# A change to a kernel

A Trainium2 kernel in raw Bass. Each change is traced through the code before it is run; then its result is given, and at the end why.

## The inputs

From the reference program:

~~~python
kernel_name = 'mk_sandwich_d4_jaxref_r4_51ba25'
~~~

The reference program's inputs, by name, type and shape:

~~~text
L0_attn_x: float32 [4, 1024, 256]
L0_attn_w_q: float32 [256, 256]
L0_attn_w_k: float32 [256, 256]
L0_attn_w_v: float32 [256, 256]
L0_attn_w_o: float32 [256, 256]
L0_ffn_W: float32 [256, 256]
L0_ffn_b: float32 [256]
L0_ffn_lora_down: float32 [4, 100]
L0_ffn_lora_up: float32 [50, 4]
L0_ffn_down_aux: float32 [100, 256]
L0_ffn_up_aux: float32 [256, 50]
L1_attn_Wq: float32 [256, 256]
L1_attn_bq: float32 [256]
L1_attn_Wk: float32 [256, 32]
L1_attn_bk: float32 [32]
L1_attn_Wv: float32 [256, 32]
L1_attn_bv: float32 [32]
L1_attn_Wo: float32 [256, 256]
L1_attn_bo: float32 [256]
L1_ffn_gate_w: float32 [256, 16]
L1_ffn_gate_b: float32 [16]
L1_ffn_shared_wg: float32 [256, 128]
L1_ffn_shared_wu: float32 [256, 128]
L1_ffn_shared_wd: float32 [128, 256]
L1_ffn_experts_wg: float32 [16, 256, 128]
L1_ffn_experts_wu: float32 [16, 256, 128]
L1_ffn_experts_wd: float32 [16, 128, 256]
L2_attn_in_proj_w: float32 [1024, 256]
L2_attn_conv_w: float32 [512, 1, 4]
L2_attn_conv_b: float32 [512]
L2_attn_x_proj_w: float32 [96, 512]
L2_attn_dt_proj_w: float32 [512, 64]
L2_attn_dt_proj_b: float32 [512]
L2_attn_A_log: float32 [512, 16]
L2_attn_D: float32 [512]
L2_attn_out_proj_w: float32 [256, 512]
L2_ffn_w1_w: float32 [1024, 256]
L2_ffn_w1_s: float32 [1024]
L2_ffn_w2_w: float32 [1024, 256]
L2_ffn_w2_s: float32 [1024]
L2_ffn_h1_w: float32 [1024, 1024]
L2_ffn_h1_s: float32 [1024]
L2_ffn_h2_w: float32 [1024, 1024]
L2_ffn_h2_s: float32 [1024]
L2_ffn_w3_w: float32 [256, 1024]
L2_ffn_w3_s: float32 [256]
L3_attn_Wq: float32 [256, 256]
L3_attn_Wk: float32 [256, 256]
L3_attn_Wv: float32 [256, 256]
L3_attn_Wo: float32 [256, 256]
L3_attn_rel_emb: float32 [32, 16]
L3_ffn_W1: float32 [1024, 256]
L3_ffn_b1: float32 [1024]
L3_ffn_W2: float32 [256, 1024]
L3_ffn_b2: float32 [256]
~~~

## The kernel

This version passes the check below. Parts that the changes do not touch are left out, as marked.

~~~python
from contextlib import ExitStack
import numpy as np
import concourse.bass as bass
from concourse import mybir
F32 = mybir.dt.float32
BF16 = mybir.dt.bfloat16
I32 = mybir.dt.int32
U32 = mybir.dt.uint32
ALU = mybir.AluOpType
ACT = mybir.ActivationFunctionType
AX = mybir.AxisListType.X
P = 128
BATCH, SEQ, D = 4, 1024, 256
TOKENS = BATCH * SEQ
TILES = TOKENS // P
KC = D // P
BT = 4
TB = BT * P
NB = TILES // BT
SEQ_TILES = SEQ // P
HEADS, HD = 16, 16
SPLIT = 6
STACK = SPLIT * HD
LN_EPS = 1e-5
def wait(eng, sem, value):
    if not isinstance(value, int) or value > 0:
        eng.wait_ge(sem, value)
# ... lines 28 to 45 left out
class Scope:
# ... lines 47 to 49 left out
    def sb(self, name, shape, dt=F32):
        return self.ctx.enter_context(self.nc.sbuf_tensor(f"{self.name}_{name}", shape, dt))
    def sem(self, name):
        self.sems.append(self.nc.alloc_semaphore(f"{self.name}_{name}"))
        return self.sems[-1]
    def release(self):
        for sem in self.sems:
# ... lines 57 to 88 left out
class PreNorm:
    def __init__(self, chip, s, source=None, turned=False):
        self.chip, self.nc, self.source, self.spread = chip, chip.nc, source, turned
        self.rows = s.sb("pre_rows", [P, BT, D])
# ... lines 93 to 95 left out
        self.turned = s.sem("turned")
# ... lines 97 to 103 left out
    def apply(self, v, n, rows_used=None):
        wait(v, self.turned, n)
# ... lines 106 to 116 left out
    def tensor(self, pe, n):
# ... lines 118 to 125 left out
        last.then_inc(self.turned, 1)
    def scalar(self, act, n, parity, used, count):
        wait(act, self.turned, n + 1)
        wait(act, used, count)
        self.nc.scalar.copy(self.xt[:, parity], self.chip.psum[:, 0:KC, :]).then_inc(self.xt_ready, 1)
class PostNorm:
# ... lines 132 to 138 left out
        self.rows = s.sb("post_rows", [P, BT, D])
        self.rows_ready = s.sem("post_rows_ready")
        self.added = s.sem("added")
    def vector(self, v, n, parity=0):
        self.statistics(v, parity)
        self.apply(v, n, parity)
    def statistics(self, v, parity=0):
        self.norm.statistics(v, lambda k: self.outs[parity][:, k, :])
    def apply(self, v, n, parity=0):
# ... lines 148 to 150 left out
    def gpsimd(self, g, n, x=None):
# ... lines 152 to 154 left out
        self.nc.gpsimd.tensor_tensor(x, x, self.rows[:], ALU.add).then_inc(self.added, 1)
# ... lines 156 to 159 left out
        loaded, cleared = s.sem("loaded"), s.sem("cleared")
# ... lines 161 to 184 left out
def projection(chip, name, weight, bias=None, source=None, lora=None, turned=False):
    nc = chip.nc
    with ExitStack() as ctx:
# ... lines 188 to 191 left out
        loaded, weight_ready = s.sem("loaded"), s.sem("weight_ready")
# ... lines 193 to 201 left out
        loads = 1 + (bias is not None) + (4 if lora else 0)
        block = ctx.enter_context(nc.Block())
        @block.sync
        def _(sp):
            sp.dma_start(w[:], weight.rearrange("(c p) n -> p c n", p=P)).then_inc(loaded, 16)
            if bias is not None:
                sp.dma_start(b[:], bias).then_inc(loaded, 16)
# ... lines 209 to 212 left out
        def _(pe):
            pre.tensor(pe, 0)
            pe.wait_ge(loaded, 16 * loads)
# ... lines 216 to 227 left out
            def step(n, parity, last_block=False):
                wait(pe, pre.xt_ready, n + 1)
                wait(pe, post.rows_ready, n - 1)
                for k in range(BT):
                    if k == BT // 2 and not last_block:
                        pre.tensor(pe, n + 1)
                    o = post.outs[parity][:, k, :]
                    for c in range(KC):
                        last = nc.tensor.matmul(o, pre.xt[:, parity, c, k * P:(k + 1) * P], w[:, c, :],
                                                start=(c == 0), stop=(c == KC - 1 and bias is None))
                    if bias is not None:
                        last = nc.tensor.matmul(o, chip.ones[0:1, :], b[:], start=False, stop=True)
                last.then_inc(projected, 1)
            paired(pe, NB, lambda n, par: step(n, par, isinstance(n, int) and n == NB - 1))
        @block.vector
        def _(v):
            pre.vector(v, 0)
            if lora:
# ... lines 246 to 248 left out
                v.wait_ge(loaded, 16 * loads)
                v.wait_ge(small_done, 3)
                nc.vector.tensor_tensor(w[:], w[:], chip.psum[:, 6:8, 0:D], ALU.add).then_inc(weight_ready, 1)
            pre.vector(v, 1)
            def step(n, parity):
                more = not (isinstance(n, int) and n >= NB - 2)
                if more:
                    pre.statistics(v, n + 2)
                wait(v, projected, n + 1)
                post.statistics(v, parity)
                if more:
                    pre.apply(v, n + 2)
                post.apply(v, n, parity)
            paired(v, NB, step)
        @block.gpsimd
        def _(g):
            pre.gpsimd(g, 0)
            pre.gpsimd(g, 1)
            def step(n, parity):
                if not (isinstance(n, int) and n >= NB - 2):
                    pre.gpsimd(g, n + 2)
                mine = None
                if turned:
                    mine = chip.x[:].rearrange("p (t h) d -> p t h d", h=2)[:, bass.ds((n - parity) * 2, BT), parity, :]
                post.gpsimd(g, n, mine)
# ... lines 274 to 278 left out
            def step(n, parity):
                if not (isinstance(n, int) and n >= NB - 2):
                    pre.scalar(act, n + 2, parity, projected, n + 1)
            paired(act, NB, step)
class Parts:
# ... lines 284 to 286 left out
        self.parts = s.sb(name + "_parts", [P, 3, width], BF16)
    def vector(self, v, value, p=P):
        nc, rest, parts = self.nc, self.rest, self.parts
# ... lines 290 to 296 left out
def attention_inputs(chip, name, wq, wk, wv, scratch, v_sb, rope=None, scale=1.0):
    nc = chip.nc
    with ExitStack() as ctx:
# ... lines 300 to 303 left out
        loaded = s.sem("loaded")
        q_done, k_done, v_done = s.sem("q_done"), s.sem("k_done"), s.sem("v_done")
        used = [s.sem("q_used"), s.sem("k_used")]
# ... lines 307 to 317 left out
        def _(sp):
# ... lines 319 to 323 left out
            def step(n, parity):
                for j in range(2):
                    wait(sp, cut[j], n + 1)
                    for part in range(3):
                        rows = scratch[j, part, :, bass.ds(n * TB, TB)]
                        for c in range(KC):
                            to = rows.rearrange("(h c e) t -> c h e t", c=KC, e=HD // KC)[c] if rope else \
                                rows[c * P:(c + 1) * P, :]
                            sp.dma_start(to, qk[j].parts[:, part, c * TB:(c + 1) * TB]).then_inc(stored[j], 16)
# ... lines 333 to 336 left out
        def _(pe):
            pre.tensor(pe, 0)
            pe.wait_ge(loaded, 16 * (5 if rope else 3))
            def step(n, parity):
                wait(pe, pre.xt_ready, n + 1)
                xt = pre.xt[:, parity]
                for j, done in ((0, q_done), (1, k_done)):
                    wait(pe, used[j], n)
# ... lines 345 to 359 left out
        def _(act):
            pre.scalar(act, 0, 0, v_done, 0)
            pre.scalar(act, 1, 1, v_done, 0)
            def step(n, parity):
                wait(act, v_done, n + 1)
                nc.scalar.copy(v_sb[:, bass.ds(n * BT, BT), :, 0:HD],
                               v_bank.rearrange("p k (h d) -> p k h d", d=HD)).then_inc(v_used, 1)
                if not (isinstance(n, int) and n >= NB - 2):
                    pre.scalar(act, n + 2, parity, v_done, n + 1)
# ... lines 369 to 373 left out
            def step(n, parity):
                if not (isinstance(n, int) and n == NB - 1):
                    pre.gpsimd(g, n + 1)
            paired(g, NB, step)
        @block.vector
        def _(v):
            pre.vector(v, 0)
            if rope:
                v.wait_ge(loaded, 80)
            def step(n, parity):
                if not (isinstance(n, int) and n == NB - 1):
                    pre.vector(v, n + 1)
                for j, done in ((0, q_done), (1, k_done)):
                    wait(v, done, n + 1)
                    if rope:
                        cs, sn = (t[:, parity * TB:(parity + 1) * TB] for t in (cos, sin))
                        re, im = banks[j][:, 0, :], banks[j][:, 1, :]
                        for o, (x1, y1, x2, y2, op) in enumerate(((re, cs, im, sn, ALU.subtract),
                                                                  (re, sn, im, cs, ALU.add))):
                            nc.vector.tensor_tensor(a[:], x1, y1, ALU.mult)
                            last = nc.vector.tensor_tensor(b[:], x2, y2, ALU.mult)
                            if o:
                                last.then_inc(used[j], 1)
                            v.drain()
                            nc.vector.tensor_tensor(turned_qk[:, o, :], a[:], b[:], op)
                            v.drain()
                    else:
                        nc.vector.tensor_scalar(turned_qk[:], banks[j], scale if j == 0 else 1.0, None,
                                                ALU.mult).then_inc(used[j], 1)
                        v.drain()
                    wait(v, stored[j], n * 96)
                    qk[j].vector(v, turned_qk[:].rearrange("p c t -> p (c t)")).then_inc(cut[j], 1)
            paired(v, NB, step)
def attention_core(chip, name, scratch, v_sb, y, scale, bias=None):
    nc = chip.nc
    items = HEADS * BATCH
    QT = SEQ_TILES
# ... lines 411 to 421 stand in the diff
        k_st = [s.sb(f"k_st{i}", [P, SEQ], BF16) for i in range(SLOTS)]
# ... lines 423 to 430 stand in the diff
        ones_ready = s.sem("ones_ready")
        s1_ready, s1_used = s.sem("s1_ready"), s.sem("s1_used")
# ... lines 433 to 451 stand in the diff
        S2_BANK = [slot % 3 for slot in range(15)] + [1]
        S2_LAST = [4, 2, 4] + [3] * 12 + [2]
        block = ctx.enter_context(nc.Block())
        def near(t):
            first = SEQ - (t + 1) * P - REACH
            lo = max(0, first)
            return lo, min(SEQ, first + NEAR), lo - first
        def pieces(t, half):
            lo, hi = half * 512, (half + 1) * 512
            if not bias:
                return [(1, lo, hi)]
            n0, n1, _ = near(t)
            cuts = [(0, lo, min(hi, n0)), (2, max(lo, n1), hi), (1, max(lo, n0), min(hi, n1))]
            return [c for c in cuts if c[1] < c[2]]
        def source(j, parts, head, batch):
            first, stride, count = parts
            part = D * TOKENS
            base = (j * 3 + first) * part + batch * SEQ
            return bass.AP(tensor=scratch.tensor, offset=base + head * HD * TOKENS,
                           ap=[[stride * part, count], [TOKENS, HD], [1, SEQ]])
        def columns(row, lo, hi):
            if not bias:
                return row[:, lo:hi]
            end = SEQ - 1 - hi
            return row[:, SEQ - 1 - lo:end if end >= 0 else None:-1]
        def moving(stack, rows, half):
# ... lines 478 to 507 stand in the diff
                head = head_of(it, b)
                if not isinstance(it, int) or it >= SLOTS:
                    wait(sp, s2_ready, (it - SLOTS + 1) * 2 * QT)
                for j, stack, groups in ((0, q_st[b], ((0, 1, 3), (0, 1, 2), (0, 1, 1))),
                                         (1, k_st[b], ((0, 0, 3), (1, 0, 2), (2, 0, 1)))):
                    row = 0
                    for g in groups:
# ... lines 515 to 562 stand in the diff
                if slot == 0:
                    wait(pe, row_ready, 64 * (item + 1))
# ... lines 565 to 582 stand in the diff
                if kt == 0:
                    wait(pe, v_ready, item + 1)
                    wait(pe, out_turned, item)
                    wait(pe, s2_used, (item + 1) * 2 * QT)
                for q in range(4):
                    last = nc.tensor.matmul(outT[q * 32:(q + 1) * 32, :], vs[b % 2][:, kt, :],
                                            probs[b % 2][:, kt, q * QUARTER:(q + 1) * QUARTER],
                                            start=(kt == 0), stop=(kt == QT - 1))
                if kt == QT - 1:
                    pe.drain()
                    pe.sem_inc(pv_done, 1)
            def step(it, m, passes):
                late = None
                for slot in range(16):
                    if late:
                        pass1(*late)
                    if "2" in passes:
                        pass2(it, m, slot // 2, slot % 2)
# ... lines 601 to 607 stand in the diff
            steps(pe, step)
        @block.vector
        def _(v):
            for i in range(SLOTS):
                last = nc.vector.memset(k_st[i][STACK:STACK + 2, :], 1.0)
# ... lines 613 to 721 stand in the diff
            def exponential(item, b, t, half):
                slot = 2 * t + half
                scores = s2[S2_BANK[slot]]
                if slot == 0:
                    wait(act, pv_done, item - 1)
                wait(act, s2_ready, item * 2 * QT + slot + 1)
                for kind, c0, c1 in pieces(t, half):
                    add = {} if kind == 1 else {"bias": far_now[b % 2][:, 2 - kind:3 - kind]}
                    last = nc.scalar.activation(columns(probs[b % 2][:, t, :], c0, c1),
                                                scores[:, c0 - half * 512:c1 - half * 512],
                                                ACT.Exp, scale=scale, **add)
                last.then_inc(s2_used, 1)
            def step(it, m, passes):
                for slot in range(16):
                    if "2" in passes:
                        exponential(it, m, slot // 2, slot % 2)
            steps(act, step)
def bias_tables(chip, name, rel_emb, onehot, tables, far):
    nc = chip.nc
    buckets = rel_emb.shape[0]
    with ExitStack() as ctx:
        s = Scope(nc, ctx, name)
        emb, hot = s.sb("emb", [buckets, HEADS]), s.sb("hot", [buckets, 4 * SEQ])
        ends = s.sb("ends", [buckets, 2, P])
        vals = s.sb("vals", [HEADS, 4 * SEQ])
        loaded, made, copied, stored = s.sem("loaded"), s.sem("made"), s.sem("copied"), s.sem("stored")
        spread, far_made = s.sem("spread"), s.sem("far_made")
        block = ctx.enter_context(nc.Block())
        @block.sync
        def _(sp):
            sp.dma_start(emb[:], rel_emb).then_inc(loaded, 16)
# ... lines 753 to 781 left out
def ternary_mlp(chip, name, w1, b1, w2, b2):
# ... lines 783 to 786 left out
    with ExitStack() as ctx:
# ... lines 788 to 794 left out
        loaded, summed, totals, ternary = s.sem("loaded"), s.sem("summed"), s.sem("totals"), s.sem("ternary")
# ... lines 796 to 830 left out
        def _(v):
            pre.vector(v, 0)
            v.wait_ge(loaded, 64)
            for i, w in enumerate((wa, wb)):
                last = nc.vector.tensor_reduce(out=sums[:, i:i + 1], in_=w[:].rearrange("p a b -> p (a b)"),
                                               axis=AX, op=ALU.add, apply_absolute_value=True)
# ... lines 837 to 854 left out
            def step(n, parity):
                if not (isinstance(n, int) and n == NB - 1):
                    pre.vector(v, n + 1)
                wait(v, projected, n + 1)
                post.vector(v, n)
# ... lines 860 to 863 left out
            def step(n, parity):
                if not (isinstance(n, int) and n == NB - 1):
                    pre.gpsimd(g, n + 1)
                post.gpsimd(g, n)
            paired(g, NB, step)
        @block.scalar
        def _(act):
            pre.scalar(act, 0, 0, projected, 0)
            act.wait_ge(loaded, 64)
            def step(n, parity):
                wait(act, projected, n)
                for j in range(HT):
                    wait(act, hid_ready, n * HT + j + 1)
                    nc.scalar.activation(h[:, j, :], chip.psum[:, 4 + j % 4, :], ACT.Gelu,
                                         bias=bias1[:, j:j + 1]).then_inc(hid_used, 1)
                if not (isinstance(n, int) and n == NB - 1):
                    pre.scalar(act, n + 1, 1 - parity, hid_ready, (n + 1) * HT)
            paired(act, NB, step)
def mixture(chip, name, gate_w, gate_b, w_up, wd, iota_row):
# ... lines 883 to 886 left out
    with ExitStack() as ctx:
# ... lines 888 to 903 left out
        loaded, loaded_w = s.sem("loaded"), s.sem("loaded_w")
# ... lines 905 to 957 left out
            def step(n, parity):
                wait(act, scored, n + 1)
                nc.scalar.activation(sigmoid[:], logits, ACT.Sigmoid).then_inc(score_ready, 1)
                for e in range(E):
                    p = (e + parity) % 2
                    wait(act, pair_ready, n * E + e + 1)
                    wait(act, h_ready, n * E + e - 1)
                    nc.scalar.activation(gate[:, p, :], chip.psum[:, 4 + 2 * p, :], ACT.Silu).then_inc(gate_ready, 1)
                    if e == 6 and not (isinstance(n, int) and n == NB - 1):
                        pre.scalar(act, n + 1, 1 - parity, out_ready, n * E)
            paired(act, NB, step)
        @block.vector
        def _(v):
# ... lines 971 to 997 left out
            def step(n, parity):
# ... lines 999 to 1005 left out
                def gather(e):
                    wait(v, out_ready, n * E + e + 1)
                    if e == 0:
                        nc.vector.tensor_tensor(acc[:], out, pre.rows[:], ALU.add).then_inc(out_used, 1)
# ... lines 1010 to 1029 left out
            def step(n, parity):
                if not (isinstance(n, int) and n == NB - 1):
                    pre.gpsimd(g, n + 1)
                post.gpsimd(g, n)
            paired(g, NB, step)
def windowed_inputs(chip, name, w_in, b_in, k_bias, v_bias, scratch, k_scratch, v_scratch, window):
    nc = chip.nc
    KV = k_scratch.shape[1]
    half, padded, v_rows = window // 2, SEQ + window, v_scratch.shape[1]
    with ExitStack() as ctx:
# ... lines 1040 to 1046 left out
        loaded, zeroed = s.sem("loaded"), s.sem("zeroed")
        q_done, kv_done, q_used, k_used = s.sem("q_done"), s.sem("kv_done"), s.sem("q_used"), s.sem("k_used")
        v_ready, q_cut, k_cut = s.sem("v_ready"), s.sem("q_cut"), s.sem("k_cut")
# ... lines 1050 to 1056 left out
        def _(sp):
# ... lines 1058 to 1063 left out
            for b in range(BATCH):
                for at in (0, half + SEQ):
                    for part in range(3):
                        sp.dma_start(k_scratch[part, :, b, at:at + half], zb[0:KV, 0:half]).then_inc(ends_stored, 16)
# ... lines 1068 to 1072 left out
            def step(n, parity):
                wait(sp, q_cut, n + 1)
                for part in range(3):
                    for c in range(KC):
                        sp.dma_start(scratch[0, part, c * P:(c + 1) * P, bass.ds(n * TB, TB)],
                                     q_parts.parts[:, part, c * TB:(c + 1) * TB]).then_inc(q_stored, 16)
                wait(sp, k_cut, n + 1)
                b = n // 2 if isinstance(n, int) else (n - parity) // 2
                at = half + parity * TB
                for part in range(3):
                    sp.dma_start(k_scratch[part, :, b, at:at + TB] if isinstance(b, int) else
                                 k_scratch[part, :, bass.ds(b, 1), at:at + TB],
                                 k_parts.parts[0:KV, part, :]).then_inc(k_stored, 16)
                wait(sp, v_ready, n + 1)
# ... lines 1087 to 1099 left out
            def step(n, parity):
                if not (isinstance(n, int) and n == NB - 1):
                    pre.gpsimd(g, n + 1)
            paired(g, NB, step)
        @block.tensor
        def _(pe):
            pre.tensor(pe, 0)
            pe.wait_ge(loaded, 64)
            def step(n, parity):
# ... lines 1109 to 1119 left out
                wait(pe, v_ready, n)
# ... lines 1121 to 1130 left out
        def _(act):
            pre.scalar(act, 0, 0, kv_done, 0)
            pre.scalar(act, 1, 1, kv_done, 0)
            def step(n, parity):
                wait(act, kv_done, n + 1)
                if not (isinstance(n, int) and n < 2):
                    pairs = n // 2 if isinstance(n, int) else (n - parity) // 2
                    wait(act, v_stored[parity], 16 * pairs)
                nc.scalar.copy(v_f[:, parity], v_bank).then_inc(v_ready, 1)
                if not (isinstance(n, int) and n >= NB - 2):
                    pre.scalar(act, n + 2, parity, kv_done, n + 1)
            paired(act, NB, step)
        @block.vector
        def _(v):
            pre.vector(v, 0)
            v.wait_ge(loaded, 64)
            def step(n, parity):
                if not (isinstance(n, int) and n == NB - 1):
                    pre.vector(v, n + 1)
                v.drain()
                wait(v, q_done, n + 1)
                for c in range(KC):
                    last = nc.vector.tensor_scalar(q_f[:, c, :], q_bank[:, c, :], bq[:, c:c + 1], None, ALU.add)
                last.then_inc(q_used, 1)
                v.drain()
                wait(v, q_stored, n * 96)
                q_parts.vector(v, q_f[:].rearrange("p c t -> p (c t)")).then_inc(q_cut, 1)
                wait(v, kv_done, n + 1)
                nc.vector.tensor_scalar(k_f[:], k_bank, bk[:], None, ALU.add).then_inc(k_used, 1)
                v.drain()
                wait(v, k_stored, n * 48)
                k_parts.vector(v, k_f[:], KV).then_inc(k_cut, 1)
            paired(v, NB, step)
def windowed_core(chip, name, scratch, k_scratch, v_scratch, y, window, band_mask):
    nc = chip.nc
    KV = k_scratch.shape[1]
    GROUPS = KV // HD
# ... lines 1168 to 1171 left out
    with ExitStack() as ctx:
        s = Scope(nc, ctx, name)
        q_st = [s.sb(f"q_st{i}", [P, SEQ], BF16) for i in range(BATCH)]
        k_st = s.sb("k_st", [P, GROUPS, BATCH, padded], BF16)
        v_sb = s.sb("v", [P, BATCH, CH, KV])
        mask = s.sb("mask", [P, KEYS], BF16)
        probs = [s.sb(f"probs{i}", [P, BT, KEYS]) for i in range(2)]
        near, rest = [s.sb(f"near{i}", [P, BT, P]) for i in range(2)], [s.sb(f"rest{i}", [P, BT, P]) for i in range(2)]
        negmax, sums, inv = s.sb("negmax", [P, 2, BT]), s.sb("sums", [P, 4, BT]), s.sb("inv", [P, BT])
        loaded = s.sem("loaded")
        stacked = [s.sem(f"stacked{i}") for i in range(BATCH)]
        scored, max_ready, exp_ready = s.sem("scored"), s.sem("max_ready"), s.sem("exp_ready")
        turned, near_ready, rest_ready = s.sem("turned"), s.sem("near_ready"), s.sem("rest_ready")
        pv_done, pv_used = s.sem("pv_done"), s.sem("pv_used")
# ... lines 1186 to 1193 left out
        def place(n, m):
            head = n // 8 if isinstance(n, int) else (n - m) // 8
# ... lines 1196 to 1205 left out
        def _(sp):
            sp.dma_start(mask[:], band_mask).then_inc(loaded, 16)
            sp.dma_start(v_sb[:], v_scratch.rearrange("b (c p) d -> p b c d", p=P)).then_inc(loaded, 16)
            part = KV * BATCH * padded
            for g in range(GROUPS):
                row = 0
                for first, count in ((0, 3), (1, 2), (2, 1)):
                    sp.dma_start(k_st[row:row + count * HD, g].rearrange("p b t -> p (b t)"),
                                 bass.AP(tensor=k_scratch.tensor,
                                         offset=k_scratch.offset + first * part + g * HD * BATCH * padded,
# ... lines 1216 to 1218 left out
            def load(head, b, first=False):
                if not first:
                    wait(sp, scored, 8 * (head - 1) + 2 * b + 2)
                row = 0
                for count in (3, 2, 1):
                    src = bass.AP(tensor=scratch.tensor, offset=head * HD * TOKENS + b * SEQ,
                                  ap=[[D * TOKENS, count], [TOKENS, HD], [1, SEQ]])
                    sp.dma_start(q_st[b][row:row + count * HD, :], src).then_inc(stacked[b], 16)
                    row += count * HD
# ... lines 1228 to 1233 left out
        def _(pe):
            pe.wait_ge(loaded, 16 * (2 + 3 * GROUPS))
            def step(n, m):
                known = isinstance(n, int)
                if not known or n + 1 < UNITS:
                    head, b, half, par = place(n + 1, (m + 1) % 8)
# ... lines 1240 to 1279 left out
        def _(v):
            def step(n, m):
# ... lines 1282 to 1287 left out
                if not known or n >= 2:
                    head, b, half, par = place(n - 2, (m + 6) % 8)
# ... lines 1290 to 1295 left out
                    mine = slice(g * HD, (g + 1) * HD) if isinstance(g, int) else bass.ds(g * HD, HD)
# ... lines 1297 to 1349 left out
def scan_and_mlp(chip, name, a, m):
# ... lines 1351 to 1360 left out
    LOADS = UNITS // 2
# ... lines 1362 to 1378 left out
        rows, xt, xtl = s.sb("rows", [P, BT, D]), s.sb("xt", [P, KC, TB]), s.sb("xtl", [P, KC, TB])
# ... lines 1380 to 1388 left out
        loaded, decay_ready, decay_exp = s.sem("loaded"), s.sem("decay_ready"), s.sem("decay_exp")
# ... lines 1390 to 1556 left out
            def turn(src, c, group):
                bank = bank_for(pe, group)
                for k in range(BT):
                    last = nc.tensor.transpose(banks[:, bank, k * P:(k + 1) * P],
                                               src[:, k, c * P:(c + 1) * P], chip.ident[:])
                last.then_inc(filled[bank], 1)
# ... lines 1563 to 1903 left out
def build(nc, a, out):
    with ExitStack() as ctx:
        chip = Chip(nc, ctx)
        load_tokens(chip, a["x"])
        scratch = nc.dram_tensor("qk_parts", (2, 3, D, TOKENS), BF16).ap()
# ... lines 1909 to 1920 left out
        if "L1_attn" in PHASES:
            window = 64
            padded = SEQ + window
            k_scratch = nc.dram_tensor("k_parts", (3, 2 * HD, BATCH, padded), BF16).ap()
# ... lines 1925 to 1956 left out
    a.update(l0f_w=t(i["L0_ffn_W"]), l0f_b=row(i["L0_ffn_b"]), l0f_down=t(i["L0_ffn_lora_down"]),
             l0f_down_aux=np.asarray(i["L0_ffn_down_aux"]), l0f_up=t(i["L0_ffn_lora_up"]),
             l0f_up_aux=t(i["L0_ffn_up_aux"]))
    halves = lambda m: np.ascontiguousarray(
        np.asarray(m).reshape(HEADS, HD // 2, 2, D).transpose(3, 2, 0, 1).reshape(D, D))
    a.update(l0_wq=halves(i["L0_attn_w_q"]), l0_wk=halves(i["L0_attn_w_k"]), l0_wv=t(i["L0_attn_w_v"]),
             l0_wo=t(i["L0_attn_w_o"]))
    angle = np.power(np.float32(10000.0), np.float32(2.0) * np.arange(HD // 2, dtype=np.float32) / np.float32(HD))
    theta = np.arange(SEQ, dtype=np.float32)[None, :] * np.tile(angle, HEADS)[:, None]
    a.update(rope_cos=np.cos(theta), rope_sin=np.sin(theta))
    a.update(l3_wq=t(i["L3_attn_Wq"]), l3_wk=t(i["L3_attn_Wk"]), l3_wv=t(i["L3_attn_Wv"]), l3_wo=t(i["L3_attn_Wo"]),
             l3_rel=np.asarray(i["L3_attn_rel_emb"]))
    a["l1_w"] = np.concatenate([np.asarray(i[f"L1_attn_W{n}"]) for n in "qkv"], axis=1)
    a.update(l1_bq=np.asarray(i["L1_attn_bq"]).reshape(-1, P).T, l1_bk=np.asarray(i["L1_attn_bk"]).reshape(-1, 1),
             l1_bv=row(i["L1_attn_bv"]), l1_wo=np.asarray(i["L1_attn_Wo"]), l1_bo=row(i["L1_attn_bo"]))
# ... lines 1972 to 1974 left out
    a.update(l2s_w_in=t(i["L2_attn_in_proj_w"]), l2s_w_x=t(i["L2_attn_x_proj_w"]), l2s_w_dt=t(i["L2_attn_dt_proj_w"]),
             l2s_w_out=t(i["L2_attn_out_proj_w"]), l2s_taps=by_channel(i["L2_attn_conv_w"]),
             l2s_conv_b=cols(i["L2_attn_conv_b"]), l2s_dt_b=cols(i["L2_attn_dt_proj_b"]),
             l2s_skip=cols(i["L2_attn_D"]), l2s_log=by_channel(i["L2_attn_A_log"]))
# ... lines 1979 to 1981 left out
    a.update(l3f_w1=t(i["L3_ffn_W1"]), l3f_b1=cols(i["L3_ffn_b1"]), l3f_w2=t(i["L3_ffn_W2"]),
             l3f_b2=row(i["L3_ffn_b2"]))
# ... lines 1984 to 1987 left out
    last = w3.reshape(2, HT // 2, P, D).transpose(0, 2, 1, 3).reshape(2, P, -1)
# ... lines 1989 to 1993 left out
    a.update(l1f_gate_w=np.asarray(i["L1_ffn_gate_w"]), l1f_gate_b=row(i["L1_ffn_gate_b"]),
             l1f_up=np.stack([shared(n).reshape(17, KC, P, P).transpose(2, 0, 1, 3) for n in ("wg", "wu")], axis=2),
             l1f_wd=shared("wd"),
             iota=np.arange(16, dtype=np.float32).reshape(1, -1))
# ... lines 1998 to 2000 left out
    far = 8 + (np.log(np.maximum(n, 1).astype(np.float32) / np.float32(8)) / np.float32(np.log(16.0))
               * np.float32(8)).astype(np.int32)
# ... lines 2003 to 2014 left out
~~~

## The check

Each version is built for the chip and then run in the instruction-level simulator with its race detector on. The run must end, and the outputs must be finite and agree with the reference within bounds. A version can fail by a data race, a semaphore race, a deadlock, NaN or inf, wrong values, a read of memory that it has not written, or a refusal by the build. The simulator fills memory that was never written with NaN and refuses most reads of bytes that still belong to an earlier tile.

## Change 1, to the kernel above

~~~diff
--- before.py
+++ after.py
@@ -411,11 +411,13 @@
     SLOTS = BATCH
     REACH = 92
     NEAR = P + 2 * REACH
+    WIDTH = SEQ + (QT - 1) * P
     LOW = -3e38
     QUARTER = SEQ // 4
     KINDS = 3
     BLOCK = 32
     NEXT = 4
+    PERIOD = 2 * BATCH if bias else BATCH
     with ExitStack() as ctx:
         s = Scope(nc, ctx, name)
         q_st = [s.sb(f"q_st{i}", [P, SEQ], BF16) for i in range(SLOTS)]
@@ -423,8 +425,10 @@
         probs = [s.sb(f"probs{i}", [P, QT, SEQ]) for i in range(2)]
         vs = [s.sb(f"vs{i}", [P, QT, BLOCK]) for i in range(2)]
         turned = [s.sb(f"turned{i}", [P, QT, BLOCK]) for i in range(2)]
+        peak = s.sb("peak", [P, 2, QT])
         rsum = [s.sb(f"rsum{i}", [P, QT, 1]) for i in range(2)]
-        negmax = s.sb("negmax", [P, QT])
+        minus = s.sb("minus", [P, QT, 1])
+        zero = s.sb("zero", [P, QT])
         nm = s.sb("nm", [P, BLOCK], BF16)
         nm_rows = [s.sb(f"nm_rows{i}", [P, BLOCK], BF16) for i in range(2)]
         stacked = [s.sem(f"stacked{i}") for i in range(SLOTS)]
@@ -433,19 +437,20 @@
         s2_ready, s2_used = s.sem("s2_ready"), s.sem("s2_used")
         row_turned, row_ready = s.sem("row_turned"), s.sem("row_ready")
         v_ready = s.sem("v_ready")
-        pv_done, out_turned, sum_ready, normed = s.sem("pv_done"), s.sem("out_turned"), s.sem("sum_ready"), s.sem("normed")
+        pv_done, out_turned, normed = s.sem("pv_done"), s.sem("out_turned"), s.sem("normed")
+        nm_high, nm_ready, v_zeroed = s.sem("nm_high"), s.sem("nm_ready"), s.sem("v_zeroed")
+        inverted, negated, s1_seen = s.sem("inverted"), s.sem("negated"), s.sem("s1_seen")
         if bias:
-            band = s.sb("band", [P, 2, 2, NEAR])
-            band_now = s.sb("band_now", [P, NEAR])
+            table = s.sb("table", [P, 2, WIDTH])
+            band = s.sb("band", [P, 2, NEAR])
             far = bias[2]
             far_now = [s.sb(f"far_now{i}", [P, KINDS]) for i in range(2)]
-            parts = s.sb("parts", [P, QT, KINDS])
-            band_ready = s.sem("band_ready")
+            negmax = s.sb("negmax", [P, QT])
+            band_ready = [s.sem(f"band_ready{i}") for i in range(2)]
             band_used = s.sem("band_used")
             band_parts = s.sb("band_parts", [P, 2, 3, NEAR], BF16)
             band_rest = s.sb("band_rest", [P, NEAR])
-            cut_now = s.sb("cut_now", [P, 3, NEAR], BF16)
-            band_cut = s.sem("band_cut")
+            band_cut, cut_step = s.sem("band_cut"), s.sem("cut_step")
         s1 = [chip.psum[:, 2 * i:2 * i + 2, :].rearrange("p b t -> p (b t)") for i in range(2)]
         s2 = [chip.psum[:, i, :] for i in (4, 5, 7)]
         outT = chip.psum[:, 6, 0:QUARTER]
@@ -478,30 +483,30 @@
             return columns(stack[0:rows, :], half * 512, (half + 1) * 512)
         PV_SLOTS = (2, 6, 10, 14)
         def steps(eng, step):
-            step(-2, 2, "b")
-            step(-1, 3, "ab")
+            step(-2, PERIOD - 2, "b")
+            step(-1, PERIOD - 1, "ab")
             step(0, 0, "ab2ln")
             step(1, 1, "ab23l")
             for m in range(2, 5):
-                step(m, m % 4, "ab23ln")
-            with eng.Fori(1, items // 4 - 3) as i:
-                for m in range(1, 5):
-                    step(4 * i + m, m % 4, "ab23ln")
+                step(m, m % PERIOD, "ab23ln")
+            with eng.Fori(0, (items - 16) // PERIOD) as i:
+                for m in range(5, 5 + PERIOD):
+                    step(PERIOD * i + m, m % PERIOD, "ab23ln")
             for m in range(items - 11, items - 3):
-                step(m, m % 4, "ab23l")
-            step(items - 3, 1, "ab23")
-            step(items - 2, 2, "a23")
-            step(items - 1, 3, "23")
+                step(m, m % PERIOD, "ab23ln" if m == items - 9 else "ab23l")
+            step(items - 3, (items - 3) % PERIOD, "ab23")
+            step(items - 2, (items - 2) % PERIOD, "a23")
+            step(items - 1, (items - 1) % PERIOD, "23")
             step(items, 0, "3")
         def head_of(it, b):
-            return it // BATCH if isinstance(it, int) else (it - b) // BATCH
-        def parity_of(head):
-            return head % 2 if isinstance(head, int) else bass.ds(head % 2, 1)
+            return it // BATCH if isinstance(it, int) else (it - b % BATCH) // BATCH
+        def loads(it, b):
+            return 32 * ((it // PERIOD if isinstance(it, int) else (it - b) // PERIOD) + 1)
         def tile(it, m, slot, passes):
             if slot % 2 or ("b" if slot >= NEXT else "a") not in passes:
                 return None
             ahead = 2 if slot >= NEXT else 1
-            return it + ahead, (m + ahead) % 4, (slot - NEXT) // 2 % QT
+            return it + ahead, (m + ahead) % PERIOD, (slot - NEXT) // 2 % QT
         @block.sync
         def _(sp):
             def load(it, b):
@@ -515,48 +520,49 @@
                         sp.dma_start(stack[row:row + g[2] * HD, :], source(j, g, head, b))\
                             .then_inc(stacked[b], 16)
                         row += g[2] * HD
-            def load_band(head):
-                parity, at = head % 2, head * 2 * SEQ
+            def load_bias(head, parity):
+                at = head * 2 * SEQ
                 if not isinstance(head, int):
-                    parity, at, loaded = bass.ds(sp.snap(parity), 1), sp.snap(at), sp.snap(32 * head)
-                    sp.wait_ge(band_ready, loaded)
-                    sp.wait_ge(band_used, loaded)
-                elif head:
-                    sp.wait_ge(band_ready, 32 * head)
-                    wait(sp, band_used, 32 * (head if head >= 2 else 0))
-                for j in range(2):
-                    rows = bias[1 - j]
-                    sp.dma_start(band[:, parity, j, :],
-                                 bass.AP(tensor=rows.tensor, offset=rows.offset + SEQ - P - REACH + at,
-                                         ap=[[1, P], [1, NEAR]])).then_inc(band_ready, 16)
+                    at, used = sp.snap(at), sp.snap(32 * head - 32)
+                    sp.wait_ge(s1_used, used)
+                    sp.wait_ge(band_used, used)
+                elif head >= 2:
+                    sp.wait_ge(s1_used, 32 * (head - 1))
+                    sp.wait_ge(band_used, 32 * (head - 1))
+                sp.dma_start(table[:, parity, :],
+                             bass.AP(tensor=bias[1].tensor, offset=bias[1].offset + at,
+                                     ap=[[1, P], [1, WIDTH]])).then_inc(band_ready[parity], 16)
+                sp.dma_start(band[:, parity, :],
+                             bass.AP(tensor=bias[0].tensor, offset=bias[0].offset + SEQ - P - REACH + at,
+                                     ap=[[1, P], [1, NEAR]])).then_inc(band_ready[parity], 16)
             if bias:
-                load_band(0)
+                load_bias(0, 0)
             for b in range(3):
                 load(b, b)
             if bias:
-                load_band(1)
+                load_bias(1, 1)
             def step(it, m, passes):
                 if "l" in passes:
-                    load(it + 3, (m + 3) % 4)
+                    load(it + 3, (m + 3) % BATCH)
                 if "a" in passes:
                     wait(sp, row_turned, it + 2)
-                    rows = q_st[(m + 1) % 4][STACK:STACK + 2, :].rearrange("a (t q r) -> a t q r", q=4, r=BLOCK)
+                    rows = q_st[(m + 1) % BATCH][STACK:STACK + 2, :].rearrange("a (t q r) -> a t q r", q=4, r=BLOCK)
                     for q in range(4):
                         sp.dma_start(rows[:, :, q, :], nm_rows[(m + 1) % 2][q * BLOCK:q * BLOCK + 2 * QT, :])\
                             .then_inc(row_ready, 16)
-                if bias and m == 0 and "n" in passes:
-                    load_band(head_of(it, 0) + 2)
+                if bias and m % BATCH == 3 and "n" in passes:
+                    load_bias(head_of(it, m) + 2, m // BATCH)
             steps(sp, step)
         @block.tensor
         def _(pe):
             def pass1(item, b, t):
                 if t == 0:
-                    wait(pe, stacked[b], 96 * (head_of(item, b) + 1))
+                    wait(pe, stacked[b % BATCH], 96 * (head_of(item, b) + 1))
                 wait(pe, s1_used, item * QT + t - 1)
                 for half in range(2):
                     last = nc.tensor.matmul(s1[t % 2][:, half * 512:(half + 1) * 512],
-                                            q_st[b][0:STACK, t * P:(t + 1) * P],
-                                            moving(k_st[b], STACK, half), start=True, stop=True)
+                                            q_st[b % BATCH][0:STACK, t * P:(t + 1) * P],
+                                            moving(k_st[b % BATCH], STACK, half), start=True, stop=True)
                 last.then_inc(s1_ready, 1)
             def pass2(item, b, t, half):
                 slot = 2 * t + half
@@ -565,18 +571,18 @@
                     wait(pe, ones_ready, 1)
                 near_ones = [c for c in pieces(t, half) if bias and c[0] == 1]
                 head = head_of(item, b)
-                if near_ones and b == 0:
+                if near_ones and b % BATCH == 0:
                     wait(pe, band_cut, head + 1)
                 wait(pe, s2_used, item * 2 * QT + slot - S2_LAST[slot] + 1)
                 scores = s2[S2_BANK[slot]]
-                last = nc.tensor.matmul(scores, k_st[b][0:STACK + 2, t * P:(t + 1) * P],
-                                        moving(q_st[b], STACK + 2, half), start=True, stop=not near_ones)
+                last = nc.tensor.matmul(scores, k_st[b % BATCH][0:STACK + 2, t * P:(t + 1) * P],
+                                        moving(q_st[b % BATCH], STACK + 2, half), start=True, stop=not near_ones)
                 for _, c0, c1 in near_ones:
                     lo, _, at = near(t)
                     at += c0 - lo
                     for part in range(3):
                         last = nc.tensor.matmul(scores[:, c0 - half * 512:c1 - half * 512], chip.identb[:],
-                                                band_parts[:, parity_of(head), part, at:at + c1 - c0],
+                                                band_parts[:, b // BATCH, part, at:at + c1 - c0],
                                                 start=False, stop=(part == 2))
                 last.then_inc(s2_ready, 1)
             def pass3(item, b, kt):
@@ -601,7 +607,7 @@
                     job, late = tile(it, m, slot, passes), None
                     if slot in PV_SLOTS and "3" in passes:
                         for kt in range(2):
-                            pass3(it - 1, (m + 3) % 4, 2 * PV_SLOTS.index(slot) + kt)
+                            pass3(it - 1, (m - 1) % PERIOD, 2 * PV_SLOTS.index(slot) + kt)
                         late = job
                     elif job:
                         pass1(*job)
@@ -613,109 +619,102 @@
             last.then_inc(ones_ready, 1)
             nc.vector.memset(nm[:], 0.0)
             v.drain()
-            if bias:
-                nc.vector.memset(parts[:], LOW)
-                v.drain()
-                v.sem_inc(band_used, 32)
-            def band_at(item, b, j, lo, width):
-                head = head_of(item, b)
-                return band[:, head % 2 if isinstance(head, int) else bass.ds(head % 2, 1), j, lo:lo + width]
+            v.sem_inc(v_zeroed, 1)
             def maximum(item, b, t):
                 if t == 0:
-                    v.drain()
-                    if bias and b == 0:
-                        wait(v, band_ready, 32 * (head_of(item, b) + 1))
-                        mine = band_at(item, b, 0, 0, NEAR)
-                        nc.vector.tensor_copy(band_now[:], mine)
-                        v.drain()
+                    wait(v, nm_ready, item - 1)
+                    if bias and b % BATCH == 0:
+                        wait(v, band_ready[b // BATCH], loads(item, b))
                 wait(v, s1_ready, item * QT + t + 1)
                 if not bias:
-                    nc.vector.tensor_reduce(out=negmax[:, t:t + 1], in_=s1[t % 2], axis=AX, op=ALU.max,
+                    nc.vector.tensor_reduce(out=peak[:, b % 2, t:t + 1], in_=s1[t % 2], axis=AX, op=ALU.max,
                                             negate=True).then_inc(s1_used, 1)
                     return
-                lo, hi, at = near(t)
-                for kind, c0, c1 in ((0, 0, lo), (2, hi, SEQ)):
-                    if c0 < c1:
-                        nc.vector.tensor_reduce(out=parts[:, t, kind:kind + 1], in_=s1[t % 2][:, c0:c1], axis=AX,
-                                                op=ALU.max)
-                nc.vector.tensor_tensor_reduce(out=s1[t % 2][:, lo:hi], in0=s1[t % 2][:, lo:hi],
-                                               in1=band_now[:, at:at + hi - lo], scale=1.0, scalar=LOW,
-                                               op0=ALU.add, op1=ALU.max, accum_out=parts[:, t, 1:2])\
+                rows = table[:, b // BATCH, t * P:t * P + SEQ]
+                v.sem_inc(s1_seen, 1)
+                nc.vector.tensor_tensor_reduce(out=s1[t % 2], in0=s1[t % 2], in1=rows, scale=1.0, scalar=LOW,
+                                               op0=ALU.add, op1=ALU.max, accum_out=peak[:, b % 2, t:t + 1])\
                     .then_inc(s1_used, 1)
-            def cut_band(item, b):
-                head = head_of(item, b)
-                mine = band_at(item, b, 1, 0, NEAR)
-                v.drain()
-                nc.vector.tensor_copy(cut_now[:, 0], mine)
-                v.drain()
-                nc.vector.tensor_tensor(band_rest[:], mine, cut_now[:, 0], ALU.subtract)
-                v.drain()
-                v.sem_inc(band_used, 32)
-                nc.vector.tensor_copy(cut_now[:, 1], band_rest[:])
-                v.drain()
-                nc.vector.tensor_tensor(cut_now[:, 2], band_rest[:], cut_now[:, 1], ALU.subtract)
-                v.drain()
-                wait(v, s2_ready, (item - BATCH) * 2 * QT)
-                nc.vector.tensor_copy(band_parts[:, parity_of(head)], cut_now[:]).then_inc(band_cut, 1)
-            def cut_maximum(item, b):
-                v.drain()
-                if bias:
-                    head = head_of(item, b)
-                    mine = far[:, head:head + 1, :] if isinstance(head, int) else far[:, bass.ds(head, 1), :]
-                    nc.vector.tensor_tensor(parts[:], parts[:], mine.to_broadcast([P, QT, KINDS]),
-                                            ALU.add)
-                    v.drain()
-                    nc.vector.tensor_reduce(out=negmax[:], in_=parts[:], axis=AX, op=ALU.max, negate=True)
-                    v.drain()
-                    nc.vector.memset(parts[:, 0:1, 2:3], LOW)
-                    nc.vector.memset(parts[:, QT - 1:QT, 0:1], LOW)
-                    wait(v, s2_used, (item - 1) * 2 * QT)
-                nc.vector.tensor_copy(nm[:, 0:QT], negmax[:])
-                if bias:
-                    nc.vector.tensor_copy(far_now[b % 2][:].unsqueeze(1), mine)
-                v.drain()
-                nc.vector.tensor_tensor(nm[:, QT:2 * QT], negmax[:], nm[:, 0:QT], ALU.subtract)
-                v.drain()
+            def turn_maximum(item, b):
+                wait(v, nm_ready, item + 1)
                 wait(v, row_ready, 64 * (item - 1))
                 nc.vector.transpose(nm_rows[b % 2][:], nm[:]).then_inc(row_turned, 1)
             def turn(item, b):
                 wait(v, pv_done, item + 1)
                 wait(v, normed, item - 1)
                 nc.vector.transpose(turned[b % 2][:].rearrange("p g d -> p (g d)"), outT).then_inc(out_turned, 1)
-                v.drain()
-                nc.vector.reciprocal(rsum[b % 2][:], turned[b % 2][:, :, HD:HD + 1]).then_inc(sum_ready, 1)
             def step(it, m, passes):
                 for slot in range(16):
-                    if bias and m == 3 and slot == 9 and "a" in passes:
-                        cut_band(it + 1, 0)
-                    if slot == NEXT and "a" in passes:
-                        cut_maximum(it + 1, (m + 1) % 4)
+                    if slot == 2 * NEXT and "a" in passes:
+                        turn_maximum(it + 1, (m + 1) % PERIOD)
                     job = tile(it, m, slot, passes)
                     if job:
                         maximum(*job)
                     if slot == 15 and "3" in passes:
-                        turn(it - 1, (m + 3) % 4)
+                        turn(it - 1, (m - 1) % PERIOD)
             steps(v, step)
         @block.gpsimd
         def _(g):
             for t in vs:
                 nc.gpsimd.memset(t[:], 0.0)
+            nc.gpsimd.memset(minus[:], -1.0)
+            nc.gpsimd.memset(zero[:], 0.0)
             g.drain()
+            g.wait_ge(v_zeroed, 1)
             def copy_v(item, b):
                 h = head_of(item, b)
                 wait(g, pv_done, item - 1)
-                nc.gpsimd.tensor_copy(vs[b % 2][:, :, 0:HD + 1], v_sb[:, b * QT:(b + 1) * QT, h, :]).then_inc(v_ready, 1)
+                nc.gpsimd.tensor_copy(vs[b % 2][:, :, 0:HD + 1], v_sb[:, b % BATCH * QT:(b % BATCH + 1) * QT, h, :]).then_inc(v_ready, 1)
             def normalise(item, b):
                 head = head_of(item, b)
-                wait(g, sum_ready, item + 1)
-                rows = y[:, b * QT:(b + 1) * QT, bass.ds(head * HD, HD)]
+                wait(g, out_turned, item + 1)
+                wait(g, normed, item - 1)
+                rows = y[:, b % BATCH * QT:(b % BATCH + 1) * QT, bass.ds(head * HD, HD)]
+                nc.gpsimd.tensor_tensor(rsum[b % 2][:], turned[b % 2][:, :, HD:HD + 1], minus[:], ALU.pow).then_inc(inverted, 1)
+                wait(g, inverted, item + 1)
                 nc.gpsimd.tensor_tensor(rows, turned[b % 2][:, :, 0:HD], rsum[b % 2][:].to_broadcast([P, QT, HD]),
                                         ALU.mult).then_inc(normed, 1)
+            def cut_maximum(item, b):
+                wait(g, s1_used, (item + 1) * QT)
+                wait(g, row_turned, item)
+                mine = peak[:, b % 2, :]
+                if bias:
+                    head = head_of(item, b)
+                    wait(g, s2_used, (item - 1) * 2 * QT)
+                    nc.gpsimd.tensor_tensor(negmax[:], mine, minus[:, :, 0], ALU.mult).then_inc(negated, 1)
+                    nc.gpsimd.tensor_copy(far_now[b % 2][:].unsqueeze(1),
+                                          far[:, head:head + 1, :] if isinstance(head, int) else far[:, bass.ds(head, 1), :])
+                    mine = negmax[:]
+                    wait(g, negated, item + 1)
+                nc.gpsimd.tensor_tensor(nm[:, 0:QT], mine, zero[:], ALU.add).then_inc(nm_high, 1)
+                wait(g, nm_high, item + 1)
+                nc.gpsimd.tensor_tensor(nm[:, QT:2 * QT], mine, nm[:, 0:QT], ALU.subtract).then_inc(nm_ready, 1)
+            def cut_band(item, b):
+                head = head_of(item, b)
+                wait(g, band_ready[b // BATCH], loads(item, b))
+                wait(g, s2_ready, (item - BATCH) * 2 * QT)
+                mine = band[:, b // BATCH, :]
+                high, middle, low = (band_parts[:, b // BATCH, i] for i in range(3))
+                none = zero[:, 0:1].to_broadcast([P, NEAR])
+                nc.gpsimd.tensor_tensor(high, mine, none, ALU.add).then_inc(cut_step, 1)
+                wait(g, cut_step, 3 * head + 1)
+                nc.gpsimd.tensor_tensor(band_rest[:], mine, high, ALU.subtract).then_inc(cut_step, 1)
+                wait(g, cut_step, 3 * head + 2)
+                g.sem_inc(band_used, 32)
+                nc.gpsimd.tensor_tensor(middle, band_rest[:], none, ALU.add).then_inc(cut_step, 1)
+                wait(g, cut_step, 3 * head + 3)
+                nc.gpsimd.tensor_tensor(low, band_rest[:], middle, ALU.subtract).then_inc(band_cut, 1)
             def step(it, m, passes):
                 if "2" in passes:
                     copy_v(it, m)
-                if "3" in passes:
-                    normalise(it - 1, (m + 3) % 4)
+                if "3" in passes and not (isinstance(it, int) and it < 2):
+                    normalise(it - 2, (m - 2) % PERIOD)
+                if isinstance(it, int) and it == items:
+                    normalise(it - 1, (m - 1) % PERIOD)
+                if "a" in passes:
+                    cut_maximum(it + 1, (m + 1) % PERIOD)
+                if bias and m % BATCH == 3 and "a" in passes:
+                    cut_band(it + 1, (m + 1) % PERIOD)
             steps(g, step)
         @block.scalar
         def _(act):
~~~

### Trace

1. The hunks in order.
 - Constants: WIDTH = 1024 + 7·128 = 1920. PERIOD = 8 with bias, 4 without.
 - Buffers: `peak` [P,2,8], `minus`, `zero`, and `table` [P,2,1920] are new. `band` shrinks to [P,2,312]. `negmax` exists only with bias. `parts`, `band_now` and `cut_now` go.
 - Semaphores: `sum_ready` goes. `nm_high`, `nm_ready`, `v_zeroed`, `inverted`, `negated`, `s1_seen` and `cut_step` arrive, and `band_ready` becomes a pair.
 - `steps`, `head_of`, `loads`, `tile`: new period and loop bounds.
 - sync: `load_bias` replaces `load_band`, at m % 4 == 3.
 - tensor: indices b % BATCH; `band_parts` by b // BATCH.
 - vector: one reduction over banks 0-1 or 2-3; the cuts and the reciprocal leave; the transpose of `nm` moves to slot 8.
 - gpsimd: takes the cuts, the `far_now` copy and the inversion; `normalise` lags by two items.

2. Loop coverage. With bias, `Fori(0, 48 // 8)` covers 8i+5..8i+12 for i = 0..5, so items 5..52. Without bias, 12 trips of four cover the same. The old loop, 4i+1..4i+4 for i = 1..12, also covered 5..52. The tail is 53..60, then 61..64. For item 8i+7, m passed is 7; `head_of` gives (8i+4)/4 = 2i+1, correct. Tile (it+2, (m+2)%8) keeps it-b divisible by 8, so `loads` is integral. Indexing holds.

3. Bias loads. Passes with "n" and m%4==3 are it = 3 (head 2, parity 0), 7 (head 3, parity 1), 11..51 (heads 4..14) and 55 = items-9 (head 15, m = 7, parity 1). Head 15 would be missing but for that special case; 59 has no "n". Each load adds 32 to its parity's semaphore. Head 5 is the third odd load and needs 96; `loads` for item 20 is 32·(20//8+1) = 96.

4. Can a load overwrite a live table? Head h waits `s1_used` ≥ 32(h-1), which is heads 0..h-2 reduced, and `band_used` ≥ 32(h-1), which is the reads of `band` in the cut of head h-2. `g.sem_inc(band_used, 32)` follows `wait(g, cut_step, 3 * head + 2)`, after both reads of `band`. Both readers have passed their `band_ready[parity]` waits by then, so two loads cannot mix counts on one semaphore. Closed for data and semaphore.

5. Table values and bounds. The old index c-first plus offset SEQ-P-REACH, with first = SEQ-(t+1)P-REACH, is c+tP. The new slice starts at tP with source offset 0, the same element. The highest source index is 127+1919 = 2046, below the head stride 2048. The far regions now come from the table instead of constants. The writes of the tables are left out; `vals` is [HEADS, 4·SEQ], consistent with two tables of 2·SEQ.

6. `peak`. Does item n overwrite item n-2 too early? Its t == 0 waits `nm_ready` ≥ n-1, so cuts 0..n-2 ended, and their reads with them. Readers wait `s1_used` ≥ 8(n+1), and each increment rides on the reducing instruction. Without bias `peak` is already negated by `negate=True`. With bias it is multiplied by -1 into `negmax`. Signs agree.
 `s1_seen` is incremented and never waited on; it reaches 512 and gates nothing.

7. `nm` crosses engines. Columns 16..31 are written by the vector memset, drained, then `v_zeroed`. The cut of item n waits `row_turned` ≥ n before rewriting, and the transpose waits `nm_ready` ≥ n+1. The low part reads the high part only after `nm_high` ≥ n+1. `negmax` is read after `negated`; its rewrite follows `row_turned` ≥ n, itself behind the earlier `nm_ready`.

8. `row_ready` ≥ 64(n-1) in `turn_maximum`: may item n-1's DMAs fill it? By slot 8 of step n-1 the vector has reduced tile 0 of item n+1 at slot 4. The tensor queue issued that matmul after `pass2(n-1, slot 0)`, which waited for `row_ready` ≥ 64n. For n ≥ 1 every earlier increment is in. No mixing.

9. `far_now`. Overwrite waits `s2_used` ≥ 16(n-1), so exponentials of item n-2 ended. Its copy carries no increment, but the nm_high operation follows it on the same queue, which the Trainium skill's TensorE page calls per-core FIFO. Each core finishes the copy before its later share, so completion of nm_ready covers it. Then the transpose, the row DMA, `pass2` and `s2_ready` lead to the activation.

10. `cut_band`. Three increments of `cut_step` per head: waits 3h+1, 3h+2, 3h+3 match. `band_parts` of parity h%2 was read by head h-2, whose last item is 4h-5; the wait `s2_ready` ≥ 16(4h-4) covers items 0..4h-5. Cuts run at it = -1, 3, ..., 59: heads 0..15. Item 4 has b = 4, parity 1. The matmul waits `band_cut` at b%4 == 0.

11. Normalising. Step it handles it-2 from it = 2; step 64 handles 62 and 63. `out_turned` ≥ item+1 is met by `turn(it-2)` at step it-1. `turned` is rewritten after `normed` ≥ item-1. `rsum` is rewritten after `normed` ≥ item-1 and read after `inverted` ≥ item+1. Sums of exponentials are positive, so power -1 is finite. Whether the builder takes `ALU.pow` on this engine the Trainium skill does not say. Operands are SBUF only, so the PSUM ban is kept.

12. Deadlock. Vector slot 8 of step it needs `nm_ready` it+2. GpSimd first needs `pv_done` it-1 (step it-1 matmuls), `out_turned` it-1 (vector step it-1 slot 15), `s1_used` 8(it+2) (slot 2 of this step), `row_turned` it+1 (last step) and `s2_used` 16·it (last step's exponentials). None lies behind slot 8. `load_bias` at it = 3 needs `s1_used` 32 and `band_used` 32, both made by step 2. The last turn, item 63, needs `normed` ≥ 62, i.e. items 0..61, done in GpSimd step 63.
 At the start, item 0 is cut at it = -1 with waits at or below zero skipped, except `s1_used` ≥ 8, met at slot 2 of that step. No cycle.

13. Space, per partition. `q_st`+`k_st` 16384; `probs` 65536; `vs`+`turned` 4096; `table` 15360; `band` 2496; `band_parts` 3744; `band_rest` 1248; small ones about 0.5 KiB. That is about 109400. Outside, judging by uses: `chip.x` and `y` 32768 each if fp32 for 32 tiles of 256, `v_sb` 32·16·17·4 = 34816, identities and ones about 1280, `far` 192. The estimate is near 211200 against about 212992. It fits by under 2 KiB, but the outer allocations are left out, so this remains a real risk. The net growth is 15360+128 less 2496+1248+1872+96, about 9.8 KB.

14. Removed drains. The vector no longer reads its own results: `peak`, `nm` and `turned` pass through semaphores on completing instructions. The in-place reduction uses the same banks as before, and the tensor engine re-enters them after `s1_used`.

15. Weighing. No unordered access, mixed count or cycle was found. Riskiest new access is the table overwrite, closed by `sp.wait_ge(s1_used, used)`. Remaining doubts are the tight space and the power operation at build. The forecast is a pass.

Verdict before the run: it passes the check (chance of passing: 82 in 100).

### Result

The version passed the check. It also gave the right result on a Trainium2 chip.

## Why change 1 passed

A near version failed with a semaphore race:

~~~text
SemaphoreRace: SP (I-29570) increments semaphore 159:l3s_band_ready from 32 to 48 and is not ordered after DVE (I-33649)'s wait for it >= 32, which can be met by SP (I-29550) (incremented it to 16), SP (I-29551) (incremented it to 32) and also by SP (I-29551) (incremented it to 32) and this update: on hardware the wait may pass after either.
~~~

From that version to this one (the hunks that bear on the fault; one other is left out):

~~~diff
--- before.py
+++ after.py
@@ -447,5 +447,5 @@
             far_now = [s.sb(f"far_now{i}", [P, KINDS]) for i in range(2)]
             negmax = s.sb("negmax", [P, QT])
-            band_ready = s.sem("band_ready")
+            band_ready = [s.sem(f"band_ready{i}") for i in range(2)]
             band_used = s.sem("band_used")
             band_parts = s.sb("band_parts", [P, 2, 3, NEAR], BF16)
@@ -501,4 +501,6 @@
         def head_of(it, b):
             return it // BATCH if isinstance(it, int) else (it - b % BATCH) // BATCH
+        def loads(it, b):
+            return 32 * ((it // PERIOD if isinstance(it, int) else (it - b) // PERIOD) + 1)
         def tile(it, m, slot, passes):
             if slot % 2 or ("b" if slot >= NEXT else "a") not in passes:
@@ -530,8 +532,8 @@
                 sp.dma_start(table[:, parity, :],
                              bass.AP(tensor=bias[1].tensor, offset=bias[1].offset + at,
-                                     ap=[[1, P], [1, WIDTH]])).then_inc(band_ready, 16)
+                                     ap=[[1, P], [1, WIDTH]])).then_inc(band_ready[parity], 16)
                 sp.dma_start(band[:, parity, :],
                              bass.AP(tensor=bias[0].tensor, offset=bias[0].offset + SEQ - P - REACH + at,
-                                     ap=[[1, P], [1, NEAR]])).then_inc(band_ready, 16)
+                                     ap=[[1, P], [1, NEAR]])).then_inc(band_ready[parity], 16)
             if bias:
                 load_bias(0, 0)
@@ -623,5 +625,5 @@
                     wait(v, nm_ready, item - 1)
                     if bias and b % BATCH == 0:
-                        wait(v, band_ready, 32 * (head_of(item, b) + 1))
+                        wait(v, band_ready[b // BATCH], loads(item, b))
                 wait(v, s1_ready, item * QT + t + 1)
                 if not bias:
@@ -630,5 +632,5 @@
                     return
                 rows = table[:, b // BATCH, t * P:t * P + SEQ]
-                v.wait_ge(ones_ready, 1)
+                v.sem_inc(s1_seen, 1)
                 nc.vector.tensor_tensor_reduce(out=s1[t % 2], in0=s1[t % 2], in1=rows, scale=1.0, scalar=LOW,
                                                op0=ALU.add, op1=ALU.max, accum_out=peak[:, b % 2, t:t + 1])\
@@ -690,5 +692,5 @@
             def cut_band(item, b):
                 head = head_of(item, b)
-                wait(g, band_ready, 32 * (head + 1))
+                wait(g, band_ready[b // BATCH], loads(item, b))
                 wait(g, s2_ready, (item - BATCH) * 2 * QT)
                 mine = band[:, b // BATCH, :]
~~~

The easiest break is in the bias loads. Heads 0 and 1 are both loaded before any step, by `load_bias(0, 0)` and `load_bias(1, 1)`, and for those heads no wait holds the second load behind a reader of the first.

The near version counted both loads on one `band_ready`. DVE's wait for `>= 32` was meant for head 0's two DMAs, likely I-29550 and I-29551. I-29570, likely head 1's first DMA, raised the count from 32 to 48 with nothing ordering it after that wait or after the increments that the wait counted. The rule comes from the message: such a wait can be met by different increments. The DMA skill page gives the chip's reason, since engine completions of two DMAs in flight can fill one count.

Here `.then_inc(band_ready[parity], 16)` separates the heads, and `loads(item, b)` counts within one parity: 32 for items 0 and 4, and 96 for item 20.

Reuse of a parity is held by `sp.wait_ge(s1_used, used)` and `sp.wait_ge(band_used, used)`. With `used` at 32·(h-1), every tile of head h-2 has been reduced and its band read, so both readers have passed their own `band_ready` waits before head h's DMAs start.

The added `v.sem_inc(s1_seen, 1)` is awaited nowhere.

The trace in hindsight. Steps 3 and 4 decided it: counts per parity, then both readers' waits passed before the next load of that parity.

Step 14 is false in "The vector no longer reads its own results": `turn_maximum` transposes all of `nm`, and columns 16..31 hold the vector's own memset, ordered by `v.drain()`.

Step 8 is false for n = 63: step 62 has no "b" in its passes, so no tile 0 of an item 64 is reduced at slot 4. Its conclusion holds, because tile 6 of item 63, reduced at slot 0 of that step, was also issued after `pass2` of item 62, slot 0, and so after `row_ready` ≥ 64·63.

Step 12 is false in "except `s1_used` ≥ 8": `cut_maximum` for item 0 also waits for `nm_high` ≥ 1 and, with bias, `negated` ≥ 1, both from earlier instructions on its own queue.

The outer allocations of step 13 and the table contents of step 5 rest on left-out lines. The result settles that the space fits, that the build takes `ALU.pow` on this engine, and that the values agree.

To carry over. When a double-buffered load has both slots filled before the first reader runs, check that a wait meant for the first load cannot also be met by the second load's increments. Counting each slot on its own semaphore, with reuse held behind every waiter, settles it.
